# A change to a kernel

A Trainium2 kernel in Tile. Each change is traced through the code before it is run; then its result is given, and at the end why.

## The inputs

The reference program's inputs, by name, type and shape:

~~~text
x: float32 [1, 2048, 256]
ctx_2048: float32 [1, 1601, 512]
mask_S_fk1: float32 [2048]
mask_S_fk0: float32 [2048]
L0_xattn_Wq: float32 [256, 1024]
L0_xattn_Wk: float32 [512, 1024]
L0_xattn_Wv: float32 [512, 1024]
L0_xattn_Wo: float32 [1024, 256]
L0_xattn_bo: float32 [256]
L0_xattn_token_indices_A: int32 [2]
L0_xattn_token_indices_B: int32 [2]
L1_xattn_wq: float32 [256, 256]
L1_xattn_wk: float32 [512, 64]
L1_xattn_wv: float32 [512, 64]
L1_xattn_wo: float32 [256, 256]
L1_xattn_norm_w: float32 [256]
L2_xattn_Wq: float32 [256, 1024]
L2_xattn_Wk: float32 [512, 1024]
L2_xattn_Wv: float32 [512, 1024]
L2_xattn_Wo: float32 [1024, 256]
L2_xattn_bo: float32 [256]
L2_xattn_token_indices_A: int32 [2]
L2_xattn_token_indices_B: int32 [2]
L3_xattn_Wq: float32 [256, 1024]
L3_xattn_Wk: float32 [512, 1024]
L3_xattn_Wv: float32 [512, 1024]
L3_xattn_Wo: float32 [1024, 256]
L3_xattn_bo: float32 [256]
L3_xattn_token_indices_A: int32 [2]
L3_xattn_token_indices_B: int32 [2]
~~~

## The kernel

This version passes the check below. Parts that the changes do not touch are left out, as marked.

~~~python
from collections import deque, namedtuple
from contextlib import ExitStack
import concourse.bass as bass
import concourse.tile as tile
from concourse import mybir
from concourse.bass import ts
from concourse.masks import make_identity
from concourse._compat import with_exitstack
FP = mybir.dt.float32
BF = mybir.dt.bfloat16
I32 = mybir.dt.int32
AF = mybir.ActivationFunctionType
ALU = mybir.AluOpType
AX = mybir.AxisListType
PSUM = bass.MemoryType.PSUM
P = 128
QB = 512
SUPPRESS = 20.0
EPS = 1e-5
Piece = namedtuple("Piece", "run cost")
# ... lines 21 to 23 left out
def tile_cross_attention_stack(ctx: ExitStack, tc: tile.TileContext, t: dict, out: bass.AP):
    nc = tc.nc
    x, cond = t["x"], t["ctx_2048"]
    _, S, C = x.shape
    _, T, CT = cond.shape
    NQ = S // P
    NC = C // P
    NCT = CT // P
    NB = S // QB
    QT = QB // P
    TCH = spans(T, P)
    NT = len(TCH)
    TBK = spans(T, 512)
    NK = len(TBK)
    TAIL, NTAIL = TBK[-1]
    masked_names = ["L0_xattn_", "L2_xattn_", "L3_xattn_"]
    NP = 19
    const = ctx.enter_context(tc.tile_pool(name="const", bufs=1))
    weights = ctx.enter_context(tc.tile_pool(name="weights", bufs=2))
    heads = ctx.enter_context(tc.tile_pool(name="heads", bufs=2))
    probs = ctx.enter_context(tc.tile_pool(name="probs", bufs=NP))
# ... lines 45 to 58 stand in the diff
        nc.scalar.dma_start(
            out=x_rows[b], in_=x[0, ts(b, QB), :].rearrange("(n p) c -> p n c", p=P)
        )
    xT_dram = [dram.tile([NB, P, NC, QB], FP, name=f"xT{l}") for l in range(4)]
    ctxT_dram = dram.tile([P, NCT, T], FP, name="ctxT")
    NL = len(masked_names)
    NTOK = 4 * NL
    def token_numbers():
        idx = const.tile([P, NTOK], I32, name="tok_idx")
        for l, name in enumerate(masked_names):
# ... lines 69 to 74 left out
        tok = const.tile([P, NTOK], FP, name="tok")
# ... lines 76 to 80 left out
    def key_order(tok):
        N = NT + NTAIL
# ... lines 83 to 96 left out
        before = probs.tile(square, FP, name="p")
# ... lines 98 to 102 left out
        pair = probs.tile(square, FP, name="p")
        first = const.tile([P, NTOK], FP, name="first")
        keep = small.tile([P, NTOK], FP, name="keep", bufs=1)
# ... lines 106 to 130 left out
        src = const.tile([P, N], FP, name="src")
# ... lines 132 to 141 left out
        nc.vector.tensor_tensor(src, src, spec, ALU.add)
        rows = const.tile([P, NT], I32, name="src_rows")
        nc.vector.tensor_copy(rows, src[:, :NT])
        return rows, src[:, NT:]
    def context_slice(c, held):
        a = TCH[c][0]
        n = sum(m for _, m in TCH[c : c + 2])
        ct = work.tile([P, NCT, 2 * P], FP, name="ct", bufs=3)
        nc.sync.dma_start(out=ct[:, :, :n], in_=ctxT_dram[:, :, a : a + n])
        for d in range(len(TCH[c : c + 2])):
            held[c + d] = lambda k, d=d: ct[:, k, d * P : (d + 1) * P]
    def first_context_slice(i):
        tiles = [probs.tile([P, 2, 512], FP, name="p") for _ in range(NCT // 2)]
        a0, n0 = TBK[i]
        for c in range(4 * i, min(4 * i + 4, NT)):
            a, n = TCH[c]
            rows = probs.tile([P, CT], FP, name="p")
            nc.gpsimd.indirect_dma_start(
# ... lines 160 to 166 stand in the diff
                to = ct[:, :, a - a0 : a - a0 + n]
                if k:
                    nc.vector.tensor_copy(to, pt[:, k : k + 2, :n])
                else:
                    nc.scalar.copy(to, pt[:, k : k + 2, :n])
# ... lines 172 to 182 stand in the diff
        for i in range(2):
            part = small.tile([P, *shape], BF, name=f"part{i}")
            nc.vector.tensor_copy(part, rest)
            nc.vector.tensor_copy(put(i), part)
            less = small.tile([P, *shape], FP, name=f"less{i}")
            nc.vector.tensor_tensor(less, rest, part, ALU.subtract)
            rest = less
        nc.vector.tensor_copy(put(2), rest)
    def token_rows():
        masks = probs.tile([P, 2, NQ], FP, name="p")
        with nc.allow_non_contiguous_dma(reason="2048 values of a mask, once"):
            nc.sync.dma_start(out=masks[:, 0, :], in_=t["mask_S_fk1"].rearrange("(n p) -> p n", p=P))
# ... lines 195 to 206 stand in the diff
                )
# ... lines 208 to 224 stand in the diff
                nc.vector.tensor_scalar(
                    marks[:, to, :], src_tail, tok[:, 4 * l + j : 4 * l + j + 1], None,
                    ALU.is_equal,
                )
                nc.vector.scalar_tensor_tensor(
                    marks[:, to, :], src_tail, tok[:, 4 * l + j + 1 : 4 * l + j + 2],
                    marks[:, to, :], ALU.is_equal, ALU.max,
# ... lines 232 to 240 stand in the diff
        for name in masked_names:
            bo_of.append(const.tile([P, NC], FP, name="bo_" + name))
            nc.gpsimd.dma_start(out=bo_of[-1], in_=t[name + "bo"].rearrange("(k p) -> p k", p=P))
# ... lines 244 to 255 stand in the diff
        BLOCKS, HEADS = 8, 2
        SUBS = [(0, 1)]
        def __init__(self, l):
            self.l, self.name = l, masked_names[l]
        def load(self, n):
            u = Block()
            u.layer, u.n = self, n
            u.kT = u.v = None
            u.wq = weights.tile([P, NC, P], FP, name="wq")
            u.wk = weights.tile([P, NCT, P], FP, name="wk", bufs=1)
            u.wv = weights.tile([P, NCT, P], FP, name="wv", bufs=1)
            for to, w in ((u.wq, "Wq"), (u.wk, "Wk"), (u.wv, "Wv")):
                nc.sync.dma_start(
                    out=to,
                    in_=t[self.name + w][:, ts(n, P)].rearrange("(k p) f -> p k f", p=P),
                )
            return u
# ... lines 273 to 280 stand in the diff
                    u.kT = heads.tile([P, T], FP, name="kT")
                a, m = TCH[c]
                pk = ps_m.tile([P, QB], FP, name="pm")[:, :m]
                for k in range(NCT):
                    nc.tensor.matmul(
                        pk, u.wk[:, k, :], ct(k)[:, :m], start=(k == 0), stop=(k == NCT - 1)
                    )
                nc.scalar.copy(u.kT[:, a : a + m], pk)
            def values(c, ct):
                if u.v is None:
                    u.v = heads.tile([P, NT, P], FP, name="v")
                m = TCH[c][1]
                pv = ps_m.tile([P, QB], FP, name="pm")[:m, :P]
                for k in range(NCT):
                    nc.tensor.matmul(
                        pv, ct(k)[:, :m], u.wv[:, k, :], start=(k == 0), stop=(k == NCT - 1)
                    )
                nc.scalar.copy(u.v[:m, c, :], pv)
            return keys, values
        def own_keys(self, u):
            return []
        def own_values(self, u):
            return []
        def query_pieces(self, unit):
            xt = unit.transposed_x()
# ... lines 306 to 312 stand in the diff
                    nc.tensor.matmul(
                        pq, unit.u.wq[:, k, :], xt[:, k, part], start=(k == 0), stop=(k == NC - 1)
                    )
# ... lines 316 to 422 stand in the diff
                m = TCH[c][1]
                pv = ps_m.tile([P, QB], FP, name="pm")[:m, :64]
                for k in range(NCT):
                    nc.tensor.matmul(
                        pv, ct(k)[:, :m], self.wv[:, k, :], start=(k == 0), stop=(k == NCT - 1)
                    )
# ... lines 429 to 509 stand in the diff
        nc.scalar.copy(xs[:, b, 0, :], pt[:, 0, :])
# ... lines 511 to 547 stand in the diff
        rows = work.tile([P, QT, C], FP, name="ct", bufs=3)
        half = QT // 2
        nc.scalar.copy(rows[:, :half, :], pt[:, :half, :])
        nc.vector.tensor_copy(rows[:, half:, :], pt[:, half:, :])
        for q0 in (0, half):
            nc.sync.dma_start(
                out=out[0, b * QB + q0 * P : b * QB + (q0 + half) * P, :].rearrange(
                    "(n p) c -> p n c", p=P
                ),
                in_=rows[:, q0 : q0 + half, :],
            )
# ... lines 559 to 565 stand in the diff
            src = rows[heads_].rearrange("(o h) p q -> o (h p q)", o=1)
            nc.sync.dma_start(out=tile_, in_=src.to_broadcast(tile_.shape))
    class Unit:
        def __init__(self, l, u, b, sub):
            self.l, self.u, self.b, self.sub = l, u, b, sub
            self.layer = u.layer
# ... lines 572 to 594 stand in the diff
                    s[:m, h, :], self.u.kT[r, a : a + m], self.q[r, :],
                    start=True, stop=(a != TAIL),
                )
            if a == TAIL:
                for h in range(2):
                    r = self.rows(h)
                    nc.tensor.matmul(
                        s[:m, h, :], tail_keys[self.layer.l][r, :], bias_rows[r, ts(self.b, QB)],
                        start=False, stop=True,
                    )
            p = self.p[c] = probs.tile([P, 2, QB], FP, name="p")
            nc.scalar.copy(p[:m], s[:m])
            if c == 1:
                self.top = work.tile([P, 2, QB], FP, name="top", bufs=1)
# ... lines 609 to 642 stand in the diff
                nc.vector.tensor_reduce(ntop, pt, AX.X, ALU.max, negate=True)
                self.spread = work.tile([P, 2, QB], FP, name="spread", bufs=1)
                on_all_partitions(
                    ntop, [(self.spread.rearrange("n h q -> n (h q)"), slice(0, 2))]
# ... lines 647 to 724 stand in the diff
                    )
# ... lines 726 to 739 stand in the diff
                nc.vector.scalar_tensor_tensor(to, py, bo, to, ALU.add, ALU.add)
# ... lines 741 to 750 stand in the diff
    made = {(0, 0): layers[0].load(0)}
    src_rows, src_tail = key_order(tok)
    units = []
    for i, (l, n) in enumerate(blocks):
        for b in range(NB):
            for sub in range(len(layers[l].SUBS)):
                units.append((i, b, sub))
    of = {}
    def unit_of(k):
        if k not in of:
            i, b, sub = units[k]
            of[k] = Unit(blocks[i][0], made[blocks[i]], b, sub)
        return of[k]
    for b in range(NB):
        first_x(b)
        keep(0, b)
# ... lines 767 to 769 left out
    keys, values = layers[0].projections(made[0, 0])
    for i in range(NK):
        ct = first_context_slice(i)
# ... lines 773 to 776 left out
    class Pieces:
# ... lines 778 to 781 left out
        def at(self, step, found):
# ... lines 783 to 803 left out
    def start_block(i):
# ... lines 805 to 807 left out
        layer = layers[l]
        nxt = made[l, n] = layer.load(n)
        loads, held = deque(), {}
# ... lines 811 to 824 left out
        first += layer.own_keys(nxt)
        second += layer.own_values(nxt)
# ... lines 827 to 829 left out
    def after(k):
        i, b, _ = units[k]
        l, n = blocks[i]
        if n + 1 < layers[l].BLOCKS or not of[k].last:
            return []
        if l + 1 == len(layers):
# ... lines 836 to 845 stand in the diff
        kv, cv = divmod(step - NT - DELAY - LAG, NT)
        scoring = unit_of(ka) if ka < len(units) else None
        exping = of[kb] if 0 <= kb < len(units) else None
        valuing = of[kv] if 0 <= kv < len(units) else None
        if scoring:
            i, b, sub = units[ka]
            place = b * len(scoring.layer.SUBS) + sub
            if place == ca == 0:
                pieces.flush()
                start_block(i)
            if place == 2 and ca == 0 and i + 1 < len(blocks):
# ... lines 857 to 882 stand in the diff
        if valuing and cv == NT - 1:
            pieces.at(step, valuing.finish() + after(kv))
            if units[kv + 1 : kv + 2] and units[kv + 1][0] != units[kv][0]:
                pieces.release()
# ... lines 887 to 893 stand in the diff
    order = mybir.DependencyInfo(mybir.DependencyClass.NoSync, mybir.DependencyReason.DATA)
    for ins in nc.cur_bb.bb.instructions:
        if ins.engine in (nc.tensor.engine, nc.scalar.engine, nc.vector.engine):
            if ins.engine in last:
                tc.add_manual_dep(ins, last[ins.engine].name, order, reason="written order")
            last[ins.engine] = ins
_PARTS = {
    "L0_xattn_": ["Wq", "Wk", "Wv", "Wo", "bo", "token_indices_A", "token_indices_B"],
    "L1_xattn_": ["wq", "wk", "wv", "wo", "norm_w"],
# ... lines 903 to 906 left out
def kernel(**inputs):
# ... lines 908 to 920 left out
    shape = arrays["in_x_dram"].shape
# ... lines 922 to 926 left out
~~~

## The check

Each version is built for the chip and then run in the instruction-level simulator with its race detector on. The run must end, and the outputs must be finite and agree with the reference within bounds. A version can fail by a data race, a semaphore race, a deadlock, NaN or inf, wrong values, a read of memory that it has not written, or a refusal by the build. The simulator fills memory that was never written with NaN and refuses most reads of bytes that still belong to an earlier tile. Tile gives a tile its slot at its first write; tiles of one tag take their slots in the order in which the code first writes them, while other ready work may be reordered; a deadlock over slots is found when the kernel is built.

## Change 1, to the kernel above

~~~diff
--- before.py
+++ after.py
@@ -45,14 +45,29 @@
     work = ctx.enter_context(tc.tile_pool(name="work", bufs=2))
     small = ctx.enter_context(tc.tile_pool(name="small", bufs=2))
     dram = ctx.enter_context(tc.tile_pool(name="dram", bufs=1, space=bass.MemoryType.DRAM))
-    ps_s = ctx.enter_context(tc.tile_pool(name="ps_s", bufs=2, space=PSUM))
-    ps_b = ctx.enter_context(tc.tile_pool(name="ps_b", bufs=1, space=PSUM))
+    ps_s = ctx.enter_context(tc.tile_pool(name="ps_s", bufs=1, space=PSUM))
     ps_o = ctx.enter_context(tc.tile_pool(name="ps_o", bufs=1, space=PSUM))
     ps_m = ctx.enter_context(tc.tile_pool(name="ps_m", bufs=1, space=PSUM))
     ident = const.tile([P, P], FP, name="ident")
     make_identity(nc, ident)
     ones = const.tile([P, P], FP, name="ones")
     nc.vector.memset(ones, 1.0)
+    banks = ps_s.tile([P, 6, QB], FP, name="s")
+    class Banks:
+        used = list(range(6))
+        def take(self, found):
+            for i in found:
+                self.used.remove(i)
+                self.used.append(i)
+        def pair(self, of=(0, 2)):
+            i = min(of, key=lambda i: max(self.used.index(i), self.used.index(i + 1)))
+            self.take((i, i + 1))
+            return banks[:, i : i + 2, :]
+        def one(self, of):
+            i = next(i for i in self.used if i < of)
+            self.take((i,))
+            return banks[:, i, :]
+    psum = Banks()
     xs = const.tile([P, NB, NC, QB], FP, name="xs")
     x_rows = [probs.tile([P, QT, C], FP, name="p") for _ in range(NB)]
     for b in range(NB):
@@ -160,7 +175,7 @@
                 out=rows[:n, :], out_offset=None, in_=cond[0],
                 in_offset=bass.IndirectOffsetOnAxis(ap=src_rows[:n, c : c + 1], axis=0),
             )
-            pt = ps_s.tile([P, NCT, P], FP, name="s")
+            pt = psum.pair().rearrange("p h (k n) -> p (h k) n", n=P)
             for k in range(NCT):
                 nc.tensor.transpose(pt[:, k, :n], rows[:n, ts(k, P)], ident[:n, :n])
             for k, ct in zip(range(0, NCT, 2), tiles):
@@ -172,11 +187,9 @@
         for k, ct in zip(range(0, NCT, 2), tiles):
             nc.sync.dma_start(out=ctxT_dram[:, k : k + 2, a0 : a0 + n0], in_=ct[:, :, :n0])
         return lambda c, k: tiles[k // 2][:, k % 2, TCH[c][0] - a0 : TCH[c][0] - a0 + P]
-    MX, RA, RB, RE = 0, 3, 6, 9
+    RA, RB, RE = 0, 3, 6
     HALVES = (0, 64)
-    max_keys = const.tile([P, P], BF, name="max_keys")
     tail_keys = [const.tile([P, NTAIL], BF, name=f"tail_keys{l}") for l in range(NL)]
-    max_cols = const.tile([P, QT, P], FP, name="max_cols")
     bias_rows = const.tile([P, S], BF, name="bias_rows")
     def three_parts(src, shape, put):
         rest = src
@@ -195,12 +208,13 @@
             nc.sync.dma_start(out=masks[:, 1, :], in_=t["mask_S_fk0"].rearrange("(n p) -> p n", p=P))
         nc.vector.tensor_scalar(masks, masks, -1.0, 1.0, ALU.mult, ALU.add)
         nc.vector.tensor_scalar(masks, masks, -SUPPRESS, None, ALU.mult)
-        nc.gpsimd.memset(max_cols, 0.0)
+        bias_cols = probs.tile([P, QT, P], FP, name="p")
+        nc.gpsimd.memset(bias_cols, 0.0)
         parts = probs.tile([P, 6, NQ], FP, name="p")
         for m in range(2):
             three_parts(masks[:, m, :], [NQ], lambda i: parts[:, 3 * m + i, :])
-        row_of = small.tile([P, 3], FP, name="row_of", bufs=1)
-        for j, (r0, r1) in enumerate(((MX, RA), (RA, RB), (RB, RE))):
+        row_of = small.tile([P, 2], FP, name="row_of", bufs=1)
+        for j, (r0, r1) in enumerate(((RA, RB), (RB, RE))):
             for h in HALVES:
                 nc.vector.tensor_reduce(
                     row_of[h : h + 64, j : j + 1], ident[h : h + 64, h + r0 : h + r1], AX.X, ALU.add
@@ -208,17 +222,13 @@
         for b in range(NB):
             for h in HALVES:
                 nc.vector.tensor_copy(
-                    max_cols[:, :, h + RA : h + RE],
+                    bias_cols[:, :, h + RA : h + RE],
                     parts[:, :, b * QT : (b + 1) * QT].rearrange("p r q -> p q r"),
                 )
             pt = ps_m.tile([P, QT, P], FP, name="pm")
             for q in range(QT):
-                nc.tensor.transpose(pt[:, q, :], max_cols[:, q, :], ident)
+                nc.tensor.transpose(pt[:, q, :], bias_cols[:, q, :], ident)
             nc.vector.tensor_copy(bias_rows[:, ts(b, QB)], pt.rearrange("p a b -> p (a b)"))
-        nc.gpsimd.memset(max_cols, 0.0)
-        nc.vector.memset(max_keys, 0.0)
-        for h in HALVES:
-            nc.vector.memset(max_keys[h : h + RA, :], 1.0)
         for l in range(NL):
             marks = probs.tile([P, 2, NTAIL], FP, name="p")
             for to, j in ((0, 0), (1, 2)):
@@ -232,9 +242,9 @@
                 )
             only = probs.tile([P, NTAIL], FP, name="p")
             nc.vector.tensor_tensor(only, marks[:, 0, :], marks[:, 1, :], ALU.is_gt)
-            nc.vector.tensor_scalar(tail_keys[l], only, row_of[:, 1:2], row_of[:, 0:1], ALU.mult, ALU.add)
+            nc.vector.tensor_scalar(tail_keys[l], only, row_of[:, 0:1], None, ALU.mult)
             nc.vector.scalar_tensor_tensor(
-                tail_keys[l], marks[:, 1, :], row_of[:, 2:3], tail_keys[l], ALU.mult, ALU.add
+                tail_keys[l], marks[:, 1, :], row_of[:, 1:2], tail_keys[l], ALU.mult, ALU.add
             )
     bo_of = []
     with nc.allow_non_contiguous_dma(reason="columns of 256 values"):
@@ -244,12 +254,18 @@
     normw = const.tile([P, NC], FP, name="normw")
     with nc.allow_non_contiguous_dma(reason="one column of 256 values"):
         nc.gpsimd.dma_start(out=normw, in_=t["L1_xattn_norm_w"].rearrange("(k p) -> p k", p=P))
-    den_rows = const.tile([P, 2], FP, name="den_rows")
+    QUARTERS = (0, 32, 64, 96)
+    den_rows = const.tile([P, 4], FP, name="den_rows")
     one_row = const.tile([P, 1], FP, name="one_row")
-    nc.gpsimd.memset(one_row, 0.0)
-    for h, r in enumerate(HALVES):
+    sel = const.tile([64, 4, 4, 32], FP, name="sel")
+    nc.gpsimd.memset(sel, 0.0)
+    for h, r in enumerate(QUARTERS):
         nc.gpsimd.tensor_copy(den_rows[:, h : h + 1], ident[:, r + 16 : r + 17])
-        nc.gpsimd.memset(one_row[r : r + RA, :], 1.0)
+        nc.gpsimd.tensor_copy(
+            sel[:, :, h, :16], ident[:64, :64].rearrange("p (g d) -> p g d", d=16)
+        )
+    nc.vector.tensor_reduce(one_row, den_rows, AX.X, ALU.add)
+    factors = const.tile([P, NB, QB], FP, name="factors")
     class Block:
         pass
     class Masked:
@@ -273,8 +289,6 @@
         def load_wo(self, u):
             u.wo = weights.tile([P, C], FP, name="wo")
             nc.sync.dma_start(out=u.wo, in_=t[self.name + "Wo"][ts(u.n, P), :])
-        def wo(self, u, sub):
-            return u.wo
         def projections(self, u):
             def keys(c, ct):
                 if u.kT is None:
@@ -306,7 +320,7 @@
             half = QB // 2
             def queries(j):
                 if j == 0:
-                    unit.q = heads.tile([P, QB], FP, name="q")
+                    unit.q = heads.tile([P, QB], FP, name="q", bufs=3)
                 part = ts(j, half)
                 pq = ps_m.tile([P, QB], FP, name="pm")[:, :half]
                 for k in range(NC):
@@ -316,107 +330,57 @@
                 nc.scalar.mul(unit.q[:, part], pq, 64 ** -0.5)
             return [(7 + j, Piece(lambda j=j: queries(j), 1.0)) for j in range(2)]
     class Grouped:
-        BLOCKS, HEADS = 4, 2
-        SUBS = [(0, 1), (2, 3)]
+        BLOCKS = 4
+        SUBS = [(0, 1, 2, 3)]
         name = "L1_xattn_"
-        OWN = 32
-        ka = vs = None
-        Q_PARTS = (0, 0, 0, 1, 1, 1, 2, 2)
-        K_PARTS = (0, 1, 2, 0, 1, 2, 0, 1)
-        def stackers(self, kind, parts):
-            both = [const.tile([P, 4, 8, 16], BF, name=f"{kind}{x}") for x in "ab"]
-            for x in both:
-                nc.gpsimd.memset(x, 0.0)
-            for j, part in enumerate(parts):
-                half = 0 if part == 0 else 64
-                nc.gpsimd.tensor_copy(
-                    both[part // 2][:, :, j, :],
-                    ident[:, half : half + 64].rearrange("p (h d) -> p h d", d=16),
-                )
-            return both
+        ks = vs = None
         def load(self, n):
             u = Block()
             u.layer, u.n = self, n
             u.kT = u.v = None
             if n == 0:
-                self.sel_q = self.stackers("sel_q", self.Q_PARTS)
-                self.sel_k = self.stackers("sel_k", self.K_PARTS)
-                self.last_q = const.tile([P, 2, P], BF, name="last_q")
-                self.last_k = const.tile([P, 4, P], BF, name="last_k")
-                nc.gpsimd.memset(self.last_q, 0.0)
-                nc.gpsimd.memset(self.last_k, 0.0)
-                for h, r in enumerate(HALVES):
-                    to = slice(r + self.OWN, r + self.OWN + 16)
-                    for i in range(2):
-                        j = 64 + 16 * self.SUBS[i][h]
-                        nc.gpsimd.tensor_copy(self.last_q[:, i, to], ident[:, j : j + 16])
-                    for g in range(4):
-                        j = 64 + 16 * g
-                        nc.gpsimd.tensor_copy(self.last_k[:, g, to], ident[:, j : j + 16])
-                self.wk = weights.tile([P, NCT, 2, 64], FP, name="wk", bufs=1)
+                self.wk = weights.tile([P, NCT, 64], FP, name="wk", bufs=1)
                 self.wv = weights.tile([P, NCT, 64], FP, name="wv", bufs=1)
-                for half in range(2):
+                for to, w in ((self.wk, "wk"), (self.wv, "wv")):
                     nc.sync.dma_start(
-                        out=self.wk[:, :, half, :],
-                        in_=t[self.name + "wk"].rearrange("(k p) f -> p k f", p=P),
-                    )
-                nc.sync.dma_start(
-                    out=self.wv, in_=t[self.name + "wv"].rearrange("(k p) f -> p k f", p=P)
-                )
-            u.wq = weights.tile([P, NC, 2, 64], FP, name="wq")
-            for half in range(2):
-                nc.sync.dma_start(
-                    out=u.wq[:, :, half, :],
-                    in_=t[self.name + "wq"][:, ts(n, 64)].rearrange("(k p) f -> p k f", p=P),
+                        out=to, in_=t[self.name + w].rearrange("(k p) f -> p k f", p=P)
+                    )
+            u.wq = weights.tile([P, NC, 4, 32], FP, name="wq")
+            nc.gpsimd.memset(u.wq, 0.0)
+            with nc.allow_non_contiguous_dma(reason="16 columns of a head at a time"):
+                for k in range(NC):
+                    nc.sync.dma_start(
+                        out=u.wq[:, k, :, :16],
+                        in_=t[self.name + "wq"][ts(k, P), ts(n, 64)].rearrange(
+                            "p (h d) -> p h d", d=16
+                        ),
+                    )
+            for k in range(NC):
+                nc.gpsimd.tensor_scalar(
+                    u.wq[:, k], u.wq[:, k], normw[:, k : k + 1], None, ALU.mult
                 )
             return u
         def load_wo(self, u):
-            u.wo_of = weights.tile([P, 2, C], FP, name="wo")
-            nc.gpsimd.memset(u.wo_of, 0.0)
-            for i in range(2):
-                for h, r in enumerate(HALVES):
-                    j = 64 * u.n + 16 * self.SUBS[i][h]
-                    nc.sync.dma_start(
-                        out=u.wo_of[r : r + 16, i, :], in_=t[self.name + "wo"][j : j + 16, :]
-                    )
-        def wo(self, u, sub):
-            return u.wo_of[:, sub, :]
-        def split(self, src, a, b, scale):
-            top = slice(64, P)
-            nc.scalar.mul(a, src, scale)
-            rest = work.tile([P, 512], FP, name="rest", bufs=1)
-            less = rest[top, : src.shape[1]]
-            nc.vector.scalar_tensor_tensor(
-                less, src[top], scale, a[top], ALU.mult, ALU.subtract
-            )
-            nc.vector.tensor_copy(a[top], less)
-            nc.vector.tensor_tensor(b[top], less, a[top], ALU.subtract)
-        def stack(self, dst, sel, j, a, b):
-            n = a.shape[1]
-            ps = ps_m.tile([P, 512], FP, name="pm")
-            nc.tensor.matmul(
-                ps[:, :n], sel[0][:, j].rearrange("p t d -> p (t d)"), a, start=True, stop=False
-            )
-            nc.tensor.matmul(
-                ps[:, :n], sel[1][64:, j].rearrange("p t d -> p (t d)"), b[64:],
-                start=False, stop=True,
-            )
-            nc.vector.tensor_copy(dst, ps[:, :n])
+            u.wo = weights.tile([P, C], FP, name="wo")
+            nc.gpsimd.memset(u.wo, 0.0)
+            for h, r in enumerate(QUARTERS):
+                nc.sync.dma_start(
+                    out=u.wo[r : r + 16, :],
+                    in_=t[self.name + "wo"][64 * u.n + 16 * h : 64 * u.n + 16 * h + 16, :],
+                )
         def projections(self, u):
             if u.n:
                 return None
             def keys(c, ct):
-                if self.ka is None:
-                    self.ka = heads.tile([P, T], BF, name="ka", bufs=1)
-                    self.kb = heads.tile([P, T], BF, name="kb", bufs=1)
+                if self.ks is None:
+                    self.ks = heads.tile([64, T], FP, name="ks", bufs=1)
                 a, m = TCH[c]
-                pk = ps_m.tile([P, QB], FP, name="pm")[:, :m]
+                pk = ps_m.tile([P, QB], FP, name="pm")[:64, :m]
                 for k in range(NCT):
                     nc.tensor.matmul(
-                        pk, self.wk[:, k].rearrange("p h d -> p (h d)"), ct(k)[:, :m],
-                        start=(k == 0), stop=(k == NCT - 1),
-                    )
-                self.split(pk, self.ka[:, a : a + m], self.kb[:, a : a + m], 1.0)
+                        pk, self.wk[:, k, :], ct(k)[:, :m], start=(k == 0), stop=(k == NCT - 1)
+                    )
+                nc.scalar.copy(self.ks[:, a : a + m], pk)
             def values(c, ct):
                 if self.vs is None:
                     self.vs = heads.tile([P, NT, 64], FP, name="vs", bufs=1)
@@ -429,81 +393,44 @@
                 nc.scalar.copy(self.vs[:m, c, :], pv)
             return keys, values
         def own_keys(self, u):
-            def begin():
-                u.kT = heads.tile([P, T], FP, name="kT")
-                both = u.kT[:, :].bitcast(BF)
-                u.k8, u.k9 = both[:, :T], both[:, T:]
-            def stacked(a, n):
+            def spread(a, n):
                 if u.kT is None:
-                    begin()
-                self.stack(
-                    u.k8[:, a : a + n], self.sel_k, u.n, self.ka[:, a : a + n],
-                    self.kb[:, a : a + n],
-                )
-            def last(a, n):
-                ps = ps_m.tile([P, 512], FP, name="pm")
+                    u.kT = heads.tile([P, T], FP, name="kT")
+                pk = ps_m.tile([P, QB], FP, name="pm")[:, :n]
                 nc.tensor.matmul(
-                    ps[:, :n], self.last_k[64:, u.n, :], self.kb[64:, a : a + n],
+                    pk, sel[:, u.n].rearrange("p h d -> p (h d)"), self.ks[:, a : a + n],
                     start=True, stop=True,
                 )
-                nc.scalar.activation(
-                    u.k9[:, a : a + n], ps[:, :n], AF.Identity, bias=one_row
-                )
-            found = []
-            for a, n in TBK:
-                found.append(Piece(lambda a=a, n=n: stacked(a, n), n / 1000))
-                found.append(Piece(lambda a=a, n=n: last(a, n), n / 2000))
-            return found
+                nc.scalar.activation(u.kT[:, a : a + n], pk, AF.Identity, bias=one_row)
+            return [Piece(lambda a=a, n=n: spread(a, n), n / 512) for a, n in TBK]
         def own_values(self, u):
             def spread():
-                u.v = heads.tile([P, NT, P], FP, name="v")
+                u.v = heads.tile([P, NT, 32], FP, name="v")
                 nc.gpsimd.memset(u.v, 0.0)
-                for r in HALVES:
-                    nc.gpsimd.memset(u.v[:, :, r + 16 : r + 17], 1.0)
-                    for c0, n, m in ((0, NT - 1, P), (NT - 1, 1, TCH[-1][1])):
-                        nc.gpsimd.tensor_copy(
-                            u.v[:m, c0 : c0 + n, r : r + 16],
-                            self.vs[:m, c0 : c0 + n, ts(u.n, 16)],
-                        )
+                nc.gpsimd.memset(u.v[:, :, 16:17], 1.0)
+                for c0, n, m in ((0, NT - 1, P), (NT - 1, 1, TCH[-1][1])):
+                    nc.gpsimd.tensor_copy(
+                        u.v[:m, c0 : c0 + n, :16], self.vs[:m, c0 : c0 + n, ts(u.n, 16)]
+                    )
             return [Piece(spread, 0.0)]
         def query_pieces(self, unit):
-            u = unit.u
-            found = []
+            xt = unit.transposed_x()
             half = QB // 2
-            if unit.sub == 0:
-                xt = unit.transposed_x()
-                def queries(j):
-                    if j == 0:
-                        u.qab = heads.tile([P, 2, QB], BF, name="q")
-                    part = ts(j, half)
-                    pq = ps_m.tile([P, QB], FP, name="pm")[:, :half]
-                    for k in range(NC):
-                        nc.tensor.matmul(
-                            pq, u.wq[:, k].rearrange("p h d -> p (h d)"), xt[:, k, part],
-                            start=(k == 0), stop=(k == NC - 1),
-                        )
-                    self.split(pq, u.qab[:, 0, part], u.qab[:, 1, part], 16 ** -0.5)
-                found = [(7 + j, Piece(lambda j=j: queries(j), 1.0)) for j in range(2)]
-            def stacked(h):
-                if h == 0:
-                    unit.q8 = work.tile([P, 2, QB], BF, name="q8", bufs=3)
-                self.stack(
-                    unit.q8[:, h, :], self.sel_q, unit.pair[h], u.qab[:, 0, :], u.qab[:, 1, :]
-                )
-            def last():
-                ps = ps_m.tile([P, QB], FP, name="pm")
-                nc.tensor.matmul(
-                    ps, self.last_q[64:, unit.sub, :], u.qab[64:, 1, :], start=True, stop=True
-                )
-                unit.max_rows = work.tile([P, QB], BF, name="max_rows", bufs=3)
-                nc.scalar.copy(unit.max_rows, ps)
-            return found + [
-                (10, Piece(lambda: stacked(0), 0.5)), (11, Piece(lambda: stacked(1), 0.5)),
-                (12, Piece(last, 0.25)),
-            ]
+            def queries(j):
+                if j == 0:
+                    unit.q = heads.tile([P, QB], FP, name="q", bufs=3)
+                part = ts(j, half)
+                pq = ps_m.tile([P, QB], FP, name="pm")[:, :half]
+                for k in range(NC):
+                    nc.tensor.matmul(
+                        pq, unit.u.wq[:, k].rearrange("p h d -> p (h d)"), xt[:, k, part],
+                        start=(k == 0), stop=(k == NC - 1),
+                    )
+                nc.vector.tensor_tensor(unit.q[:, part], pq, factors[:, unit.b, part], ALU.mult)
+            return [(7 + j, Piece(lambda j=j: queries(j), 1.0)) for j in range(2)]
     layers = [Masked(0), Grouped(), Masked(1), Masked(2)]
     def first_x(b):
-        pt = ps_s.tile([P, NC, QB], FP, name="s")
+        pt = psum.pair()
         for k in range(NC):
             for q in range(QT):
                 nc.tensor.transpose(pt[:, k, ts(q, P)], x_rows[b][:, q, ts(k, P)], ident)
@@ -511,37 +438,30 @@
         nc.vector.tensor_copy(xs[:, b, 1, :], pt[:, 1, :])
     def keep(l, b):
         nc.sync.dma_start(out=xT_dram[l][b], in_=xs[:, b])
-    def normalize(l, b):
+    def norm_factors(l, b):
         held = {}
         def squares():
             held["x"] = work.tile([P, NC, QB], FP, name="xT")
             nc.scalar.activation(held["x"], xs[:, b], AF.Square)
         def rms():
-            pt = ps_m.tile([P, QB], FP, name="pm")
-            for k in range(NC):
-                nc.tensor.matmul(
-                    pt, ones, held["x"][:, k, :], start=(k == 0), stop=(k == NC - 1)
-                )
-            held["rms"] = work.tile([P, QB], FP, name="rest", bufs=1)
-            nc.vector.tensor_scalar(held["rms"], pt, 1.0 / C, EPS, ALU.mult, ALU.add)
-            nc.scalar.activation(held["rms"], held["rms"], AF.Sqrt)
-        def divide(q):
-            part = ts(q, P)
-            by = held["rms"][:, part]
+            pt = ps_m.tile([P, QT], FP, name="pm")
+            for q in range(QT):
+                for k in range(NC):
+                    nc.tensor.matmul(
+                        pt[:, q : q + 1], held["x"][:, k, columns(q)], ones[:, :1],
+                        start=(k == 0), stop=(k == NC - 1),
+                    )
+            by = small.tile([P, 1, QT], FP, name="factor")
+            nc.vector.tensor_scalar(by[:, 0, :], pt, 16.0 / C, 16.0 * EPS, ALU.mult, ALU.add)
+            nc.scalar.activation(by, by, AF.Sqrt)
             nc.vector.reciprocal(by, by)
-            for k in range(NC):
-                nc.vector.scalar_tensor_tensor(
-                    held["x"][:, k, part], xs[:, b, k, part], normw[:, k : k + 1], by,
-                    ALU.mult, ALU.mult,
-                )
-            if q == QT - 1:
-                nc.sync.dma_start(out=xT_dram[l][b], in_=held["x"])
+            on_all_partitions(by, [(factors[:, b, :], slice(0, 1))])
         return [
-            (9, Piece(squares, 0.0)), (10, Piece(rms, 2.0)),
-            *((11 + q // 2, Piece(lambda q=q: divide(q), 0.0)) for q in range(QT)),
+            (9, Piece(lambda: keep(l, b), 0.0)), (9, Piece(squares, 0.0)),
+            (10, Piece(rms, 1.5)),
         ]
     def rows_out(b):
-        pt = ps_s.tile([P, QT, C], FP, name="s")
+        pt = psum.pair().rearrange("p h (q c) -> p (h q) c", c=C)
         for q in range(QT):
             for k in range(NC):
                 nc.tensor.transpose(pt[:, q, ts(k, P)], xs[:, b, k, ts(q, P)], ident)
@@ -559,7 +479,8 @@
     def columns(q):
         return slice(q, QB, QT)
     def on_all_partitions(cols, to):
-        rows = dram.tile([2, P, QT], FP, name="cols", bufs=4)
+        n = cols.shape[1]
+        rows = dram.tile([4, P, QT], FP, name="cols", bufs=4)[:n]
         with nc.allow_non_contiguous_dma(reason="1024 values, four at a time"):
             nc.sync.dma_start(out=rows.rearrange("h p q -> p h q"), in_=cols)
         for tile_, heads_ in to:
@@ -572,23 +493,18 @@
             self.pair = self.layer.SUBS[sub]
             self.masked = isinstance(self.layer, Masked)
             self.p = [None] * NT
-        @staticmethod
-        def rows(h):
-            return slice(64 * h, 64 * h + 64)
+        def rows(self, h, n=None):
+            size = P // len(self.pair)
+            return slice(size * h, size * h + (n or size))
         def transposed_x(self):
             if self.masked and self.u.n == 0:
                 return xs[:, self.b]
             xt = work.tile([P, NC, QB], FP, name="xT")
             nc.sync.dma_start(out=xt, in_=xT_dram[self.l][self.b])
             return xt
-        def scores(self, c, spare):
-            if self.masked:
-                self.masked_scores(c)
-            else:
-                self.grouped_scores(c, spare)
         def masked_scores(self, c):
             a, m = TCH[c]
-            s = ps_s.tile([P, 2, QB], FP, name="s")
+            s = psum.pair()
             for h in range(2):
                 r = self.rows(h)
                 nc.tensor.matmul(
@@ -609,34 +525,32 @@
                 nc.vector.tensor_tensor(self.top, s, self.p[0], ALU.max)
             elif c:
                 nc.vector.tensor_tensor(self.top[:m], s[:m], self.top[:m], ALU.max)
-        def grouped_scores(self, i, spare):
-            if i == 0:
-                self.top = small.tile([P, 2, QT, NK], FP, name="row_top")
-            s = spare()
+        def row_maxima(self, i, h, s):
+            if i == 0 and h == 2:
+                self.top = small.tile([P, 4, QT, NK], FP, name="row_top")
             full = QT * (NK - 1)
+            r = self.rows(h, 16)
             if i < full:
                 q, k = divmod(i, NK - 1)
                 todo = [(q, *TBK[k], 0)]
             else:
                 todo = [(q, TAIL, NTAIL, q * NTAIL) for q in range(QT)]
             for q, a, n, at in todo:
-                for h in range(2):
-                    nc.tensor.matmul(
-                        s[:, h, at : at + n], self.q8[:, h, ts(q, P)], self.u.k8[:, a : a + n],
-                        start=True, stop=True,
-                    )
+                nc.tensor.matmul(
+                    s[:, at : at + n], self.q[r, columns(q)], self.u.kT[r, a : a + n],
+                    start=True, stop=True,
+                )
             if i < full:
-                nc.vector.tensor_reduce(self.top[:, :, q, k : k + 1], s, AX.X, ALU.max)
+                nc.vector.tensor_reduce(self.top[:, h, q, k : k + 1], s, AX.X, ALU.max)
             else:
                 nc.vector.tensor_reduce(
-                    self.top[:, :, :, NK - 1],
-                    s[:, :, : QT * NTAIL].rearrange("p h (q k) -> p h q k", k=NTAIL),
-                    AX.X, ALU.max,
+                    self.top[:, h, :, NK - 1],
+                    s[:, : QT * NTAIL].rearrange("p (q k) -> p q k", k=NTAIL), AX.X, ALU.max,
                 )
         def maxima(self):
-            ntop = self.ntop = small.tile([P, 2, QT], FP, name="ntop")
+            ntop = small.tile([P, len(self.pair), QT], FP, name="ntop")
             if self.masked:
-                pt = ps_s.tile([P, 2, QT, P], FP, name="s")
+                pt = psum.pair().rearrange("p h (q k) -> p h q k", k=P)
                 for h in range(2):
                     for q in range(QT):
                         nc.tensor.transpose(pt[:, h, q, :], self.top[:, h, columns(q)], ident)
@@ -647,78 +561,66 @@
                 )
             else:
                 nc.vector.tensor_reduce(ntop, self.top, AX.X, ALU.max, negate=True)
-                by_half = max_cols.rearrange("p q (h c) -> p h q c", h=2)
-                three_parts(ntop, [2, QT], lambda i: by_half[:, :, :, MX + i])
+                on_all_partitions(
+                    ntop,
+                    [(self.q[r + 16 : r + 17, :], slice(h, h + 1)) for h, r in enumerate(QUARTERS)],
+                )
         def maxima_spread(self):
-            if self.masked:
-                self.less = ps_b.tile([P, 2, QB], FP, name="b")
-                nc.scalar.copy(self.less, self.spread)
-                return
-            pt = ps_s.tile([P, QT, P], FP, name="s")
-            for q in range(QT):
-                nc.tensor.transpose(pt[:, q, :], max_cols[:, q, :], ident)
-            rows = pt.rearrange("p a b -> p (a b)")
-            for r in HALVES:
-                nc.vector.tensor_copy(self.max_rows[r : r + RA, :], rows[r : r + RA, :])
+            self.less = psum.pair((4,))
+            nc.scalar.copy(self.less, self.spread)
         def subtract(self, c):
-            if self.masked:
-                m = TCH[c][1]
-                nc.vector.tensor_tensor(self.p[c][:m], self.p[c][:m], self.less[:m], ALU.add)
-        def exp(self, c, spare):
-            u = self.u
+            m = TCH[c][1]
+            nc.vector.tensor_tensor(self.p[c][:m], self.p[c][:m], self.less[:m], ALU.add)
+        def masked_exp(self, c):
+            m = TCH[c][1]
+            p = self.p[c]
+            nc.scalar.activation(p[:m], p[:m], AF.Exp)
+            if c == 0:
+                self.sums = work.tile([P, 2, QB], FP, name="sums")
+                nc.gpsimd.tensor_copy(self.sums, p)
+            else:
+                nc.gpsimd.tensor_tensor(self.sums[:m], self.sums[:m], p[:m], ALU.add)
+        def grouped_exp(self, c, h, s):
             a, m = TCH[c]
-            if self.masked:
-                p = self.p[c]
-                nc.scalar.activation(p[:m], p[:m], AF.Exp)
-                if c == 0:
-                    self.sums = work.tile([P, 2, QB], FP, name="sums")
-                    nc.gpsimd.tensor_copy(self.sums, p)
-                else:
-                    nc.gpsimd.tensor_tensor(self.sums[:m], self.sums[:m], p[:m], ALU.add)
-                return
-            s = spare()
-            for h in range(2):
-                nc.tensor.matmul(
-                    s[:m, h, :], u.k8[:, a : a + m], self.q8[:, h, :], start=True, stop=False
-                )
-            for h in range(2):
-                r = self.rows(h)
-                nc.tensor.matmul(
-                    s[:m, h, :], u.k9[r, a : a + m], self.max_rows[r, :], start=False, stop=True
-                )
-            p = self.p[c] = probs.tile([P, 2, QB], FP, name="p")
-            nc.scalar.activation(p[:m], s[:m], AF.Exp)
-        def values(self, c):
+            r = self.rows(h, 17)
+            nc.tensor.matmul(
+                s[:m], self.u.kT[r, a : a + m], self.q[r, :], start=True, stop=True
+            )
+            if h % 2 == 0:
+                p = probs.tile([P, 2, QB], FP, name="p")
+                self.p[c] = (self.p[c] or ()) + (p,)
+            nc.scalar.activation(self.p[c][h // 2][:m, h % 2, :], s[:m], AF.Exp)
+        def values(self, c, part=None):
             u = self.u
             _, m = TCH[c]
-            if c == 0:
+            if c == 0 and not part:
                 self.po = ps_o.tile([P, QB], FP, name="po")
-            for h in range(2):
+            for h in range(len(self.pair)):
                 r = self.rows(h)
-                nc.tensor.matmul(
-                    self.po[r, :], u.v[:m, c, r], self.p[c][:m, h, :],
-                    start=(c == 0), stop=(c == NT - 1),
-                )
-            if c == NT - 1:
+                if self.masked:
+                    to, v, p = self.po[r, :], u.v[:m, c, r], self.p[c][:m, h, :]
+                else:
+                    at = ts(part, QB // 2)
+                    to, v = self.po[r, at], u.v[:m, c, :]
+                    p = self.p[c][h // 2][:m, h % 2, at]
+                nc.tensor.matmul(to, v, p, start=(c == 0), stop=(c == NT - 1))
+            if c == NT - 1 and part != 0:
                 self.oT = work.tile([P, QB], FP, name="oT", bufs=1)
                 nc.scalar.copy(self.oT, self.po)
         @property
         def last(self):
             return self.sub == len(self.layer.SUBS) - 1
-        def denominators(self, h):
-            if h == 0:
-                self.rden = small.tile([P, 2, QT], FP, name="rden")
-            rden = self.rden
+        def denominators(self):
+            rden = small.tile([P, len(self.pair), QT], FP, name="rden")
             if self.masked:
-                pt = ps_m.tile([P, QT, P], FP, name="pm")
-                for q in range(QT):
-                    nc.tensor.transpose(pt[:, q, :], self.sums[:, h, columns(q)], ident)
-                nc.vector.tensor_reduce(rden[:, h, :], pt, AX.X, ALU.add)
-                if h == 0:
-                    return
+                pt = psum.pair().rearrange("p h (q k) -> p h q k", k=P)
+                for h in range(2):
+                    for q in range(QT):
+                        nc.tensor.transpose(pt[:, h, q, :], self.sums[:, h, columns(q)], ident)
+                nc.vector.tensor_reduce(rden, pt, AX.X, ALU.add)
                 nc.vector.reciprocal(rden, rden)
             else:
-                pd = ps_m.tile([P, QT, 2], FP, name="pm")
+                pd = ps_m.tile([P, QT, 4], FP, name="pm")
                 for q in range(QT):
                     nc.tensor.matmul(
                         pd[:, q, :], self.oT[:, columns(q)], den_rows, start=True, stop=True
@@ -726,14 +628,14 @@
                 nc.vector.reciprocal(rden, pd.rearrange("p q h -> p h q"))
             self.by = work.tile([P, QB], FP, name="by", bufs=1)
             on_all_partitions(
-                rden, [(self.by[self.rows(h)], slice(h, h + 1)) for h in range(2)]
+                rden,
+                [(self.by[self.rows(h)], slice(h, h + 1)) for h in range(len(self.pair))],
             )
         def divide(self):
             nc.gpsimd.tensor_tensor(self.oT, self.oT, self.by, ALU.mult)
         def project(self, k):
             py = ps_m.tile([P, QB], FP, name="pm")
-            wo = self.layer.wo(self.u, self.sub)
-            nc.tensor.matmul(py, wo[:, ts(k, P)], self.oT, start=True, stop=True)
+            nc.tensor.matmul(py, self.u.wo[:, ts(k, P)], self.oT, start=True, stop=True)
             to = xs[:, self.b, k, :]
             if self.masked and self.u.n == self.layer.BLOCKS - 1:
                 bo = bo_of[self.layer.l][:, k : k + 1]
@@ -741,10 +643,10 @@
             else:
                 nc.vector.tensor_tensor(to, py, to, ALU.add)
         def finish(self):
-            found = [(1 + h, Piece(lambda h=h: self.denominators(h), 0.5)) for h in range(2)]
-            if not self.masked:
-                found = [(1, Piece(lambda: self.denominators(0), 1.0))]
-            found.append((5, Piece(self.divide, 0.0)))
+            found = [
+                (2 if self.masked else 1, Piece(self.denominators, 1.0)),
+                (5, Piece(self.divide, 0.0)),
+            ]
             return found + [(7 + k, Piece(lambda k=k: self.project(k), 1.0)) for k in range(NC)]
     blocks = [(l, n) for l, layer in enumerate(layers) for n in range(layer.BLOCKS)]
     tok = token_numbers()
@@ -836,10 +738,9 @@
             return [(9, Piece(lambda: rows_out(b), 1.0))]
         if isinstance(layers[l + 1], Masked):
             return [(9, Piece(lambda: keep(l + 1, b), 0.0))]
-        return normalize(l + 1, b)
+        return norm_factors(l + 1, b)
     DELAY, LAG = 4, 1
     N = len(units) * NT
-    turn = 0
     for step in range(N + NT + DELAY + LAG + 16):
         ka, ca = divmod(step, NT)
         kb, cb = divmod(step - NT - DELAY, NT)
@@ -857,26 +758,29 @@
                 layers[blocks[i + 1][0]].load_wo(made[blocks[i + 1]])
         top = of[ka - 1] if 0 < ka <= len(units) and ca < DELAY else None
         three = not (scoring and scoring.masked) and not (exping and exping.masked)
-        def spare():
-            nonlocal turn
-            turn += 1
-            if three and turn % 3 == 0:
-                return ps_b.tile([P, 2, QB], FP, name="b")
-            return ps_s.tile([P, 2, QB], FP, name="s")
+        singles = 6 if three else 4
         if step == 3:
             token_rows()
-        if exping:
+        if exping and exping.masked:
             exping.subtract(cb)
-        if scoring:
-            scoring.scores(ca, spare)
-        if exping:
-            exping.exp(cb, spare)
+        if scoring and scoring.masked:
+            scoring.masked_scores(ca)
+        if exping and exping.masked:
+            exping.masked_exp(cb)
         if top and ca == 0:
             top.maxima()
-        if valuing:
+        if valuing and valuing.masked:
             valuing.values(cv)
-        if top and ca == DELAY - 1:
+        if top and top.masked and ca == DELAY - 1:
             top.maxima_spread()
+        for part in range(2):
+            for j in range(2):
+                if scoring and not scoring.masked:
+                    scoring.row_maxima(ca, 2 * (1 - part) + j, psum.one(singles))
+                if exping and not exping.masked:
+                    exping.grouped_exp(cb, 2 * part + j, psum.one(singles))
+            if valuing and not valuing.masked:
+                valuing.values(cv, part)
         if scoring and ca == 5 and ka + 1 < len(units):
             ahead = unit_of(ka + 1)
             pieces.at(step - ca, ahead.layer.query_pieces(ahead))
@@ -887,7 +791,7 @@
         share = 0.0
         if scoring:
             units_left = NB * len(scoring.layer.SUBS) - place - ca / NT
-            own = 6.0 if scoring.masked else 4.6
+            own = 6.0 if scoring.masked else 5.0
             share = (pieces.left() + own * units_left) / (NT * units_left)
         pieces.step(step, share, 1.0 if top and top.masked and ca == 0 else 0.0)
     last = {}
~~~

### Trace

1. The hunks in order.
- PSUM: `ps_s` becomes one tile `banks` [P, 6, QB] (six banks). `ps_b` goes. `Banks.pair` and `Banks.one` hand out slices.
- `first_context_slice`: `pt` comes from `psum.pair()`.
- The constants `max_keys` and `max_cols` go. `RA, RB, RE = 0, 3, 6`, `bias_cols` uses tag "p", and `row_of` has two columns.
- New `QUARTERS`, `den_rows` [P, 4], `one_row`, `sel`, `factors`.
- Masked `wo()` goes, and "q" gets bufs=3.
- Grouped: four heads per unit in 32-row quarters, fp32 `ks`, `kT`, `v` [P, NT, 32], and `wq` padded and scaled by `normw`.
- `normalize` becomes `norm_factors`. `on_all_partitions` takes n heads.
- Unit: `row_maxima`, `maxima`, `grouped_exp`, `values(c, part)`, `denominators`.
- Main loop: a part loop, with `singles` 6 or 4.

2. PSUM space: 6 + 1 (`ps_o`) + 1 (`ps_m`) = 8 banks of 2 KiB, which fits. The rearrangements merge h (step 512) with an inner step that fills 512, so they are regular. Banks 4 and 5 hold `less`. Can `one` take them while `less` lives? `three` is false while the exping unit is masked, so `singles` is 4 and i < 4. This closes.

3. Mask rows: `row_of` column 0 marks rows 0..2 and column 1 rows 3..5 of each half. `bias_cols` is zeroed before its six columns are filled. `tail_keys[l]` is first written by the `only` product and then added to. The roles match the old columns 1 and 2.

4. Constants: `den_rows` column h is one at row 32h+16, and `one_row` is their sum. `sel[:, g, h, :16]` picks row 16g+d into column 32h+d, and the rest is zero by the memset. So `kT` holds the keys at 32h..32h+15, 1.0 at 32h+16 and zero below. Every byte is written before it is read.

5. Queries: `u.wq` is zeroed, filled by two DMAs and scaled by `normw` on GpSimd in SBUF, which is legal. The factor is 1/sqrt(16·mean + 16·EPS) = 0.25/rms, the old scale 16 ** -0.5 included. In `rms`, four groups share one bank, but each q ends before the next q starts, so clearing bits leaves finished data intact. That differs from groups left open together, so this closes.

6. Is `factors[:, b]` written before the query piece reads it? `i < full` with one tail trip needs NT = 4(NK-1)+1. A masked p tile lives NT+DELAY+LAG+1 steps in 19 slots, which gives NT = 13. For unit k the last value is at 13k+30, so `rms` is at 13k+40. The query of unit k+4 is placed at 13(k+3)+7 = 13k+46. `keep` at 13k+39 precedes the x load at 13k+44. The body of `Pieces` is left out, but the placements are in order.

7. Maxima: at i = 0 the part loop calls h = 2 first (`2 * (1 - part) + j`), and that is where `self.top` is created. `columns(q)` pairs partition p with query 4p+q, and the DRAM row flattens as (p q), the same order. The DMA into `self.q[r + 16]` precedes exp by DELAY = 4 steps and is tracked. `row_maxima` reads 16 rows and `grouped_exp` 17, so the maximum enters only the exp scores. "q" has the units ka-1, ka and ka+1 live, which is three slots.

8. Could the "p" slots deadlock when grouped exp meets masked scoring? Let masked scoring begin at s1.
- At s1+16 there are 17 masked tiles and the chunk-11 pair, 19 in all. The chunk-12 exp of h=0 needs a slot, so it waits for `values(11, 1)`.
- On PE, before that, stand the score matmuls h=1..3. The masked pair took two of banks 0..3. The four singles use all four, each once, and wait only for ACT and DVE reads written earlier. PE reaches `values(11, 1)`, both tiles free, and 17 + 2 = 19.
- At s1+17 the masked copy needs an 18th masked slot. PE goes on to `values(12, ...)` without waiting for that copy. No cycle.

9. Different row tiles into one bank: `grouped_exp` takes a bank for each h from `psum.one`. The tail loop of `row_maxima` stays in one h. A reused bank is written again only after its reader. This closes.

10. The output accumulator. `self.po = ps_o.tile([P, QB], FP, name="po")` is one bank of 512 fp32. For a grouped unit, `at = ts(part, QB // 2)`, `to = self.po[r, at]`, and `start=(c == 0)`. What does part 1 do to part 0's open group?
- Trip cv=0, part 0, h=0: rows 0..31, columns 0..255, start=True. The bits of that bank × quadrant are cleared, then those of columns 0..255 are set.
- Trip cv=0, part 1, h=0: rows 0..31, columns 256..511, start=True. The Trainium skill's PSUM page says a `first_mm` matmul clears the whole 2 KiB bank on the quadrants written, so the bits of columns 0..255 go too. Their data stays.
- Trip cv=1, part 0: start=False onto clear bits, so it overwrites. Chunk 0's sum in columns 0..255 is lost. Its bits are now set.
- Trip cv=1, part 1: the bits of columns 256..511 are set, so it adds correctly.
- Trips cv=6 and cv=12 add in both halves.
The same holds for h=1, 2, 3 in their own quadrants. PE is kept in written order by the manual dependencies, so the order is fixed.

11. Does anything restore the lost chunk? `values` sets start only from c, and no memset of `po` is printed. Row 32h+16, the denominator, loses chunk 0 as well, so the quotient is a finite softmax over the remaining keys. For queries 0..255 of every 512-query block, 128 of somewhat over 1536 keys are ignored, in all four blocks of L1. The masked path has one start per 64-row half over the full width, in separate quadrants, so it is sound.

12. Remaining: `denominators` of four columns matches `den_rows`. `by` is filled by four 32-row DMAs. `wo` rows 16..31 of each quarter are zero. SBUF gains about 12 KiB (`factors` at 2 KiB per block of queries, `sel`, the third "q") and loses `q8`, `max_rows`, `rest`, the stackers and `max_cols`, so growth is not a concern.

13. Weighing: slots, banks, order and first writes hold. The one fault, certain on every schedule, is the second start in the `po` bank, which clears the first half's bits and drops chunk 0 from half the queries. On a chip no error or NaN follows from it. The forecast is finite, wrong values; the doubt is whether the bounds are tight enough to see a loss of roughly 8 percent of the keys in one layer.

Verdict before the run: it gives wrong values (chance of passing: 17 in 100).

### Result

The version deadlocked.

~~~text
DeadlockException: Deadlock detected!
Tile wo_15070 (needed by I-15071, InstDMACopy from kernel.py::291) is waiting for a slot of tag 'wo' (without tag= or offset=, a tile's tag is its name) of pool 'weights' (bufs=2); all of that tag's slots are held by wo_11855, wo_13498.
Tile wq_15578 (needed by I-15581, InstDMACopy from kernel.py::284) is waiting for a slot of tag 'wq' (without tag= or offset=, a tile's tag is its name) of pool 'weights' (bufs=2); all of that tag's slots are held by wq_12663, wq_14432.
Tile wk_15579 (needed by I-15582, InstDMACopy from kernel.py::284) is waiting for a slot of tag 'wk' (without tag= or offset=, a tile's tag is its name) of pool 'weights' (bufs=1); all of that tag's slots are held by wk_14433.
Tile ct_14927 (needed by I-14928, InstDMACopy from kernel.py::165) is waiting for a slot of tag 'ct' (without tag= or offset=, a tile's tag is its name) of pool 'work' (bufs=3); all of that tag's slots are held by ct_14438, ct_14440, ct_14442.
Tile wv_15580 (needed by I-15583, InstDMACopy from kernel.py::284) is waiting for a slot of tag 'wv' (without tag= or offset=, a tile's tag is its name) of pool 'weights' (bufs=1); all of that tag's slots are held by wv_14434.
Tile xT_15925 (needed by I-15926, InstDMACopy from kernel.py::503) is waiting for a slot of tag 'xT' (without tag= or offset=, a tile's tag is its name) of pool 'work' (bufs=2); all of that tag's slots are held by xT_15442, xT_15698.
Tile p_14863 (needed by I-14864, InstActivation from kernel.py::592) is waiting for a slot of tag 'p' (without tag= or offset=, a tile's tag is its name) of pool 'probs' (bufs=19); all of that tag's slots are held by p_14446, p_14477, p_14501, p_14524, p_14547, p_14572, p_14610, p_14633, p_14661, p_14688, p_14712, p_14735, p_14763, p_14789, p_14826, p_14831, p_14840, p_14850, p_14854.
If the tiles on a line above must be live at the same time, raise bufs= for their tag or give some of them another tag.
[cut]
~~~

## Trying a fix

Tile p_14863 is the h=2 tile of `grouped_exp`. Let masked scoring begin at s1. At s1+15 the 19 holders are 16 masked tiles (p_14446 to p_14789, p_14826, p_14850), both tiles of grouped chunk 10 (p_14831, p_14840) and p_14854, the first of chunk 11. The change doubled the grouped tiles and wrote `values(cv, 1)`, the last reader of chunk 10, after this request. Step 8 relied on PE running ahead to free them; the message shows that they were not freed. The text is cut after p. One repair fits the slots in written order: values before the exps, and 20 slots, since at s1+17 18 masked tiles meet the chunk-12 pair. Full-width values also remove step 10's second start in the `po` bank.

~~~diff
--- before.py
+++ after.py
@@ -38,5 +38,5 @@
     TAIL, NTAIL = TBK[-1]
     masked_names = ["L0_xattn_", "L2_xattn_", "L3_xattn_"]
-    NP = 19
+    NP = 20
     const = ctx.enter_context(tc.tile_pool(name="const", bufs=1))
     weights = ctx.enter_context(tc.tile_pool(name="weights", bufs=2))
@@ -591,19 +591,17 @@
                 self.p[c] = (self.p[c] or ()) + (p,)
             nc.scalar.activation(self.p[c][h // 2][:m, h % 2, :], s[:m], AF.Exp)
-        def values(self, c, part=None):
+        def values(self, c):
             u = self.u
             _, m = TCH[c]
-            if c == 0 and not part:
+            if c == 0:
                 self.po = ps_o.tile([P, QB], FP, name="po")
             for h in range(len(self.pair)):
                 r = self.rows(h)
                 if self.masked:
-                    to, v, p = self.po[r, :], u.v[:m, c, r], self.p[c][:m, h, :]
+                    v, p = u.v[:m, c, r], self.p[c][:m, h, :]
                 else:
-                    at = ts(part, QB // 2)
-                    to, v = self.po[r, at], u.v[:m, c, :]
-                    p = self.p[c][h // 2][:m, h % 2, at]
-                nc.tensor.matmul(to, v, p, start=(c == 0), stop=(c == NT - 1))
-            if c == NT - 1 and part != 0:
+                    v, p = u.v[:m, c, :], self.p[c][h // 2][:m, h % 2, :]
+                nc.tensor.matmul(self.po[r, :], v, p, start=(c == 0), stop=(c == NT - 1))
+            if c == NT - 1:
                 self.oT = work.tile([P, QB], FP, name="oT", bufs=1)
                 nc.scalar.copy(self.oT, self.po)
@@ -770,5 +768,5 @@
         if top and ca == 0:
             top.maxima()
-        if valuing and valuing.masked:
+        if valuing:
             valuing.values(cv)
         if top and top.masked and ca == DELAY - 1:
@@ -780,6 +778,4 @@
                 if exping and not exping.masked:
                     exping.grouped_exp(cb, 2 * part + j, psum.one(singles))
-            if valuing and not valuing.masked:
-                valuing.values(cv, part)
         if scoring and ca == 5 and ka + 1 < len(units):
             ahead = unit_of(ka + 1)
~~~

In written order the demand is now 18 tiles at s1+15, 19 at s1+16 and 20 at s1+17, so no slot depends on an engine running ahead. One more "p" slot costs 4 KiB per partition, less than the roughly 8 KiB net that the change frees. Each quadrant of `po` has one start over its full width, so chunk 0 stays. Left as doubts are another fault behind the deadlock and the bounds. Chance of passing: 75 in 100.

The patched version passed the check.

The run confirms that the three changes together pass the check; the patched version was not run on a chip. Neither the slot count, the earlier values nor the full-width `po` write was tested alone. The patch cures the fault for the check. It gives up the split of the grouped values into two column halves among the exps, and it spends one more 4 KiB slot per partition. Freed space of "roughly 8 KiB net" is an estimate from sizes partly left out.

## Why change 1 failed

Step 8 closed without a cycle, and the build found a deadlock. One rule behind the request comes from the check: a tile takes its slot at its first write, and tiles of one tag are first written in the order of the code. In that order the failing version asks for 16 + 2 + 2 = 20 tiles at s1+15, which is the request in the message. Its peak is at s1+16: 17 masked tiles, the chunk-11 pair and the chunk-12 pair, 21 against `NP = 19`. Before the change each grouped chunk had one tile, so the same step needed 17 + 1 + 1 = 19, exactly `NP`. Why PE did not reach `values(10, 1)` is not printed.

The second fault is step 10's. By the Trainium skill's PSUM page, a `first_mm` matmul clears the bits of its whole bank on the quadrants it writes, so a group left open there is overwritten by its next matmul. The build stopped before values could be compared, so no run shows this fault.

On a chip. The build stops while the instructions are being ordered, so no program exists and nothing reaches a chip.

The trace in hindsight. Step 8 went wrong. It began at s1+16 ("17 masked tiles and the chunk-11 pair, 19 in all") and passed over s1+15, where the tag is already full when the h=2 tile is asked for. It then closed with "No cycle", assuming that the build would let PE run past a blocked ACT write. The printed code gave a safer test: count live tiles in written order and compare the peak with `NP = 19`, which the change leaves untouched. Step 13's "slots ... hold" repeats the error.

Steps 10 and 11 hold by the PSUM rule. The patched version has one start per quadrant over the full width of `po`, so it lacks that fault. Whether the check would have shown it was not run.

To carry over. When a change makes a stage allocate more tiles of a shared tag, or writes their last reader later, recount the live tiles in written order at every step, above all where two stages or layer types overlap, and treat a peak above `bufs` as a likely deadlock even if another engine seems able to run ahead.
